# A change to a kernel

A Trainium2 kernel in raw Bass. Each change is traced through the code before it is run; then its result is given, and at the end why.

## The inputs

The reference program's inputs, by name, type and shape:

~~~text
x: float32 [16, 112, 256]
ctx_1024: float32 [16, 375, 256]
mask_Bx1xSxS2_ff1: float32 [16, 1, 112, 375]
g_xattn: float32 [2]
g_ffn: float32 [2]
L0_xattn_Wq: float32 [256, 1024]
L0_xattn_Wk: float32 [256, 1024]
L0_xattn_Wv: float32 [256, 1024]
L0_xattn_Wo: float32 [1024, 256]
L0_xattn_bo: float32 [256]
L0_ffn_w_gate: float32 [768, 256]
L0_ffn_w_up: float32 [768, 256]
L0_ffn_w_down: float32 [256, 768]
L1_xattn_wq_w: float32 [256, 256]
L1_xattn_wq_b: float32 [256]
L1_xattn_wk_w: float32 [256, 256]
L1_xattn_wk_b: float32 [256]
L1_xattn_wv_w: float32 [256, 256]
L1_xattn_wv_b: float32 [256]
L1_xattn_wo_w: float32 [256, 256]
L1_xattn_wo_b: float32 [256]
L1_ffn_norm_weight: float32 [256]
L1_ffn_router_w: float32 [8, 256]
L1_ffn_sw1: float32 [256, 1024]
L1_ffn_sb1: float32 [1024]
L1_ffn_sw2: float32 [1024, 256]
L1_ffn_sb2: float32 [256]
L1_ffn_ew1: float32 [8, 256, 1024]
L1_ffn_eb1: float32 [8, 1024]
L1_ffn_ew2: float32 [8, 1024, 256]
L1_ffn_eb2: float32 [8, 256]
~~~

## The kernel

This version passes the check below. Parts that the changes do not touch are left out, as marked.

~~~python
import concourse.bass as bass
from concourse import mybir
from contextlib import ExitStack
F32 = mybir.dt.float32
F16 = mybir.dt.float16
U32 = mybir.dt.uint32
I32 = mybir.dt.int32
ALU = mybir.AluOpType
ACT = mybir.ActivationFunctionType
AX = mybir.AxisListType
B, S, D, NC = 16, 112, 256, 375
T = B * S
KD = D // 128
NKV, KV = 3, 125
H = 16
# ... lines 16 to 22 left out
E = 8
# ... lines 24 to 29 left out
GW = TG * S
NP = H // 2
# ... lines 32 to 35 left out
def wait(eng, sem, n):
    if not (isinstance(n, int) and n <= 0):
        eng.wait_ge(sem, n)
class Chain:
    def __init__(self, eng, sem):
        self.eng, self.sem, self.n = eng, sem, 0
    def __call__(self, instruction):
        self.n += 1
        instruction.then_inc(self.sem, 1)
        self.eng.wait_ge(self.sem, self.n)
# ... lines 46 to 59 left out
def setup_phase(nc, A, x_res, ident32, ident16, gates, tanh_g):
    with ExitStack() as ctx:
# ... lines 62 to 66 left out
        def _(sp):
            sp.dma_start(x_res[:], A["x"].rearrange("(t p) d -> p t d", p=S)).then_inc(x_in, 16)
# ... lines 69 to 83 left out
def norm_phase(nc, tag, x_res, ident32, xh, xl, n_out=None, rms_w=None, quant=None):
    with ExitStack() as ctx:
# ... lines 86 to 96 left out
        chain, var_ready, std_ready = sem(f"{tag}_chain"), sem(f"{tag}_var_ready"), sem(f"{tag}_std_ready")
# ... lines 98 to 103 left out
        def _(dve):
            link = Chain(dve, chain)
# ... lines 106 to 126 left out
            statistics(x_res, 1e-5, False)
            for t in range(B):
                last = nc.vector.tensor_scalar(xn[:, t, :], x_res[:, t, :], mv[:, t, 0:1], rstd[:, t:t + 1],
# ... lines 130 to 154 left out
        def _(pool):
            if quant is not None:
                pool.wait_ge(amax_part, 1)
                nc.gpsimd.partition_all_reduce(amax[:, 1:2], amax[:, 0:1], 128,
                                               bass.bass_isa.ReduceOp.max).then_inc(amax_all, 1)
# ... lines 160 to 207 left out
def products(nc, out, pairs):
    n = len(pairs)
    for i, (wh, wl, mh, ml) in enumerate(pairs):
        nc.tensor.matmul(out, wh, mh, start=(i == 0), stop=False)
        nc.tensor.matmul(out, wh, ml, start=False, stop=False)
        last = nc.tensor.matmul(out, wl, mh, start=False, stop=(i == n - 1))
    return last
def attention0_phase(nc, A, x_res, xh, xl, ident32, ident16, tanh_g):
    SC = float(DH0) ** -0.5 / (WS * WS)
    with ExitStack() as ctx:
# ... lines 218 to 229 left out
        gate = sb("a0_gate", [S, 1])
        ctx32 = sb("a0_ctx32", [128, KD, NC])
        ch, cl = sb("a0_ch", [128, KD, NC], F16), sb("a0_cl", [128, KD, NC], F16)
        ks = sb("a0_ks", [128, H, NC], F16)
        qs = sb("a0_qs", [128, H, 2, S], F16)
# ... lines 235 to 239 left out
        rsum, rinv = sb("a0_rsum", [S, H]), sb("a0_rinv", [S, H])
        on = sb("a0_on", [S, IN0])
        oth, otl = sb("a0_oth", [128, CK0, S], F16), sb("a0_otl", [128, CK0, S], F16)
        ps_s = ps("a0_ps_s", [128, 2, 512])
        ps_t = ps("a0_ps_t", [128, 2, 1024], F16)
        ps_o = ps("a0_ps_o", [128, 2, 512])
        ps_j = ps("a0_ps_j", [128, 2, 512])
        names = ("ctx_in", "bo_in", "pt_zeroed", "ctx_hi", "ctx_lo", "scored", "max_ready", "exp_done", "ph_done",
                 "pl_done", "p_transposed", "pt_ready", "pv_done", "job_done", "job_hi", "job_lo", "o_ready",
                 "wo_done", "x_done", "chain", "p_chain")
# ... lines 250 to 310 stand in the diff
            sp.dma_start(ctx32[:], A["ctxT"][:, :, 0:NC].rearrange("k p n -> p k n")).then_inc(ctx_in, 16)
            with sp.Fori(1, B) as b:
                sp.wait_ge(ctx_lo, b)
                sp.dma_start(ctx32[:], A["ctxT"][:, :, bass.ds(b * NC, NC)].rearrange("k p n -> p k n")
                             ).then_inc(ctx_in, 16)
        @block.tensor
        def _(pe):
            def project(name, bank, b_q):
                if name[0] == "V":
                    c, t = int(name[1]), int(name[2])
                    last = products(nc, ps_j[0:KV, bank, :], [
                        (ch[:, k, t * KV:(t + 1) * KV], cl[:, k, t * KV:(t + 1) * KV],
                         wv[:, 0, k, c * 512:(c + 1) * 512], wv[:, 1, k, c * 512:(c + 1) * 512])
                        for k in range(KD)])
                elif name[0] == "K":
                    p = int(name[1])
                    last = products(nc, ps_j[:, bank, 0:NC], [
                        (wk[:, 0, k, p * 128:(p + 1) * 128], wk[:, 1, k, p * 128:(p + 1) * 128],
                         ch[:, k, :], cl[:, k, :]) for k in range(KD)])
                elif name[0] == "Q":
                    for i in range(4):
                        p = 4 * int(name[1]) + i
                        last = products(nc, ps_j[:, bank, i * S:(i + 1) * S], [
                            (wq[:, 0, k, p * 128:(p + 1) * 128], wq[:, 1, k, p * 128:(p + 1) * 128],
                             xh[:, k, bass.ds(b_q * S, S)], xl[:, k, bass.ds(b_q * S, S)]) for k in range(KD)])
                else:
                    for i in range(4):
                        k = 4 * int(name[2]) + i
# ... lines 339 to 368 stand in the diff
                                    mm = nc.tensor.transpose(ps_t[0:KV, i, c:c + S],
                                                             src[:, arg % 4, i, t * KV:(t + 1) * KV],
                                                             ident16[0:S, 0:S])
                            mm.then_inc(p_transposed, 1)
# ... lines 373 to 385 stand in the diff
                                (pt[:, h % 4, 0, t, :], pt[:, h % 4, 1, t, :], vh[:, t, hc], vl[:, t, hc])
# ... lines 387 to 405 stand in the diff
                wait(act, ctx_in, 16 * b + 16)
                nc.scalar.activation(ch[:], ctx32[:], ACT.Copy).then_inc(ctx_hi, 1)
            def evacuate(name, bank, number):
                wait(act, job_done, number + 1)
                if name[0] == "V":
                    c, t = int(name[1]), int(name[2])
                    last = nc.scalar.activation(vh[:, t, c * 512:(c + 1) * 512], ps_j[0:KV, bank, :], ACT.Copy)
                elif name[0] == "K":
                    p = int(name[1])
                    for i in range(2):
                        r = slice(64 * i, 64 * i + 64)
                        last = nc.scalar.activation(ks[r, 2 * p + i, :], ps_j[r, bank, 0:NC], ACT.Copy)
                elif name[0] == "Q":
                    p = int(name[1])
                    for i in range(2):
                        r = slice(64 * i, 64 * i + 64)
                        last = nc.scalar.activation(
                            qs[r, 8 * p + i:8 * p + 8:2, 0, :],
                            ps_j[r, bank, 0:4 * S].rearrange("p (h s) -> p h s", h=4), ACT.Copy)
                else:
                    k = 4 * int(name[2])
                    last = nc.scalar.activation(flat(oth[:, k:k + 4, :]), ps_j[:, bank, 0:4 * S], ACT.Copy)
                last.then_inc(job_hi, 1)
# ... lines 429 to 458 stand in the diff
                pool.wait_ge(ph_done, b * NP + (p + 1))
                nc.gpsimd.tensor_tensor(pl[:, p % 4, :, :], p32[:, p % 2, :, :], ph[:, p % 4, :, :],
                                        ALU.subtract).then_inc(pl_done, 1)
            nc.gpsimd.memset(pt[:], 0.0).then_inc(pt_zeroed, 1)
            with pool.Fori(0, B) as b:
                for p in range(NP):
                    low(b, p)
        @block.vector
        def _(dve):
            link = Chain(dve, chain)
            wait(dve, bo_in, 16)
            nc.vector.tensor_copy(gate[:], tanh_g[0:S, 0:1])
            link(nc.vector.tensor_scalar(bo_g[:], bo[:], tanh_g[0:S, 0:1], None, ALU.mult))
            link(nc.vector.tensor_scalar(gate[:], tanh_g[0:S, 0:1], 1.0 / (WS * WS), None, ALU.mult))
            def split_context(b):
                wait(dve, ctx_hi, b + 1)
                nc.vector.tensor_tensor(cl[:], ctx32[:], ch[:], ALU.subtract).then_inc(ctx_lo, 1)
            def evacuate(name, bank, number, dup_wait):
                wait(dve, job_hi, number + 1)
# ... lines 478 to 481 left out
                elif name[0] == "K":
# ... lines 483 to 499 left out
                        hh = slice(8 * p + i, 8 * p + 8, 2)
                        last = nc.vector.tensor_copy(qs[o, hh, :, :], qs[r, hh, :, :])
                else:
                    k = 4 * int(name[2])
                    last = nc.vector.tensor_tensor(flat(otl[:, k:k + 4, :]), ps_j[:, bank, 0:4 * S],
                                                   flat(oth[:, k:k + 4, :]), ALU.subtract)
# ... lines 506 to 526 stand in the diff
                                                ).then_inc(max_ready, 1)
# ... lines 528 to 535 stand in the diff
                            ).then_inc(pt_ready, 1)
                    elif what == "C":
# ... lines 538 to 561 stand in the diff
        wup, wgt = (sb(f"f0_{n}", [128, 2, KD, FF0], F16) for n in ("wup", "wgt"))
        wdn = sb("f0_wdn", [128, 2, OC0, D], F16)
        quantise_weights(nc, A, wup, wgt, wdn, ident32)
        U, G = sb("f0_U", [128, OC0, T]), sb("f0_G", [128, OC0, T])
        sg_t = sb("f0_sig", [128, 2, T])
        m_c = sb("f0_mc", [128, 1])
        mx = sb("f0_mx", [128, 8])
# ... lines 569 to 573 left out
        names = ("job_done", "copied", "reduced", "mx_part", "mx_all", "chain", "scal", "g_rounded", "g_int", "sig_done",
                 "u_rounded", "t_done", "g2_rounded", "w_done", "o_rounded", "o_split", "down_done", "x_done")
        (job_done, copied, reduced, mx_part, mx_all, chain, scal, g_rounded, g_int, sig_done, u_rounded, t_done,
         g2_rounded, w_done, o_rounded, o_split, down_done, x_done) = (sem(f"f0_{n}") for n in names)
# ... lines 578 to 581 left out
        def _(pe):
            def group(g):
                for j in range(NJ):
                    w, o = (wup, wgt)[j // OC0], j % OC0
                    wait(pe, copied, g * NJ + (j - 5))
                    mm = products(nc, pj[:, j % 6, 0:GW], [
                        (w[:, 0, k, o * 128:(o + 1) * 128], w[:, 1, k, o * 128:(o + 1) * 128],
                         xh[:, k, bass.ds(g * GW, GW)], xl[:, k, bass.ds(g * GW, GW)]) for k in range(KD)])
                    mm.then_inc(job_done, 1)
# ... lines 591 to 593 left out
            for t in range(B):
                g = t // TG
                pe.wait_ge(o_split, g + 1)
                if t >= 2:
                    pe.wait_ge(x_done, t - 1)
                i = t % TG
                mm = products(nc, po[0:S, t % 2, 0:D], [
                    (oh[:, g % 2, o, i * S:(i + 1) * S], ol[:, g % 2, o, i * S:(i + 1) * S],
                     wdn[:, 0, o, :], wdn[:, 1, o, :]) for o in range(OC0)])
                mm.then_inc(down_done, 1)
# ... lines 604 to 609 left out
        def _(act):
            with act.Fori(0, NG) as g:
                for j in range(NJ):
                    dst, o = (U, G)[j // OC0], j % OC0
                    act.wait_ge(job_done, g * NJ + (j + 1))
                    nc.scalar.activation(dst[:, o, bass.ds(g * GW, GW)], pj[:, j % 6, 0:GW], ACT.Copy
# ... lines 616 to 635 left out
        def _(pool):
            for n in range(3):
# ... lines 638 to 640 left out
                nc.gpsimd.partition_all_reduce(am[:, c:c + k], mx[:, c:c + k], 128, bass.bass_isa.ReduceOp.max
# ... lines 642 to 650 left out
        def add_down(dve, g, gate):
            for t in range(g * TG, (g + 1) * TG):
                dve.wait_ge(down_done, t + 1)
                nc.vector.scalar_tensor_tensor(out=x_res[:, t, :], in0=po[0:S, t % 2, 0:D], scalar=gate[:],
                                               in1=x_res[:, t, :], op0=ALU.mult, op1=ALU.add).then_inc(x_done, 1)
        @block.vector
        def _(dve):
            link = Chain(dve, chain)
            gmx = sb("f0_gmx", [128, NG, 2])
            omx = sb("f0_omx", [128, 2, OC0])
            gate = sb("f0_gate", [S, 1])
            nc.vector.memset(m_c[:], MAGIC)
            with dve.Fori(0, NG) as g:
                for i, src in enumerate((U, G)):
                    dve.wait_ge(copied, g * NJ + (i + 1) * OC0)
                    nc.vector.tensor_reduce(gmx[:, bass.ds(g, 1), i:i + 1].rearrange("p a b -> p (a b)"),
                                            src[:, :, bass.ds(g * GW, GW)], AX.XY, ALU.max,
# ... lines 668 to 704 left out
            link(nc.vector.tensor_scalar(gate[:], sc[0:S, 8:9], tanh_g[0:S, 2:3], KU, ALU.mult, ALU.mult))
            nc.vector.tensor_copy(sc[:, 11:12], sc[:, 10:11]).then_inc(scal, 1)
            for g in range(NG):
# ... lines 708 to 715 left out
                if g >= 1:
                    add_down(dve, g - 1, gate)
            add_down(dve, NG - 1, gate)
def quantise_weights(nc, A, wup, wgt, wdn, ident32):
    NU, ND = OC0 * D, KD * FF0
    NW = 2 * NU + ND
    with ExitStack() as ctx:
# ... lines 723 to 727 left out
        w_in, chain, ready, transposed, hi_done, lo_done = (sem(f"qw_{n}") for n in (
            "w_in", "chain", "ready", "transposed", "hi_done", "lo_done"))
        groups = []
        for m, dst in enumerate((wup, wgt)):
            for k in range(KD):
                for o0 in range(0, OC0, 3):
                    groups.append((dst, k, o0 * 128, [m * NU + o * D + k * 128 for o in range(o0, o0 + 3)]))
# ... lines 735 to 765 left out
        def _(pe):
            pe.wait_ge(ready, 1)
            for n, (dst, k, c0, srcs) in enumerate(groups):
                if n >= 4:
                    pe.wait_ge(lo_done, n - 3)
                for i, s in enumerate(srcs):
                    mm = nc.tensor.transpose(tp[:, n % 4, i * 128:(i + 1) * 128], q[:, s:s + 128], ident32[:])
                mm.then_inc(transposed, 1)
# ... lines 774 to 779 left out
def attention1_phase(nc, A, x_res, xh, xl, ident32, ident16, tanh_g):
# ... lines 781 to 783 left out
    with ExitStack() as ctx:
# ... lines 785 to 793 left out
        gate = sb("a1_gate", [S, 1])
# ... lines 795 to 812 left out
        ps_o = ps("a1_ps_o", [128, 512])
# ... lines 814 to 818 left out
        (small_in, mask_in, ctx_in, pt_zeroed, own_made, ctx_hi, ctx_lo, scored, masked, max_ready, exp_done,
         ph_done, pl_done, p_transposed, pt0_ready, pt1_ready, pv_done, job_done, job_hi, job_lo, qm_ready,
         o_ready, wo_done, x_done, chain, bias_ready) = (sem(f"a1_{n}") for n in names)
        def steps(engine, first, last):
# ... lines 823 to 852 left out
        FIRST = ["K0", "Q0", "K1", "Q1"]
# ... lines 854 to 858 left out
        def job_number(b, kind, name):
            if kind == "first":
                return len(FIRST) + jobs0.index(name)
            if kind == "tail":
                return N0 + (B - 2) * NJ + len(jobs_last)
            return b * NJ + (N0 - NJ + (jobs_last if kind == "last" else jobs).index(name))
        def bank_of(kind, name):
            return job_number(0 if kind == "mid" else B - 1, kind, name) % 2
        def walk(eng, engine, body):
            body(0, "first", steps(engine, True, False))
            with eng.Fori(1, B - 1) as b:
                body(b, "mid", steps(engine, False, False))
            body(B - 1, "last", steps(engine, False, True))
# ... lines 872 to 877 left out
        def _(sp):
# ... lines 879 to 882 left out
            with sp.Fori(1, B) as b:
                sp.wait_ge(ctx_lo, b)
# ... lines 885 to 887 left out
        def _(pe):
            def project(name, bank, b_next):
                i = int(name[1]) if name != "OT" else 0
                if name[0] == "V":
                    last = products(nc, ps_j[0:KV, bank, 0:D], [
                        (ch[:, k, i * KV:(i + 1) * KV], cl[:, k, i * KV:(i + 1) * KV], wv[:, 0, k, :], wv[:, 1, k, :])
                        for k in range(KD)])
                elif name[0] == "K":
                    last = products(nc, ps_j[:, bank, 0:NC], [
                        (wk[:, 0, k, i * 128:(i + 1) * 128], wk[:, 1, k, i * 128:(i + 1) * 128],
                         ch[:, k, :], cl[:, k, :]) for k in range(KD)])
                elif name[0] == "Q":
                    last = products(nc, ps_j[:, bank, 0:S], [
                        (wq[:, 0, k, i * 128:(i + 1) * 128], wq[:, 1, k, i * 128:(i + 1) * 128],
                         xh[:, k, bass.ds(b_next * S, S)], xl[:, k, bass.ds(b_next * S, S)]) for k in range(KD)])
                else:
                    for k in range(KD):
                        last = nc.tensor.transpose(ps_j[:, bank, k * S:(k + 1) * S], on[:, k * 128:(k + 1) * 128],
                                                   ident32[0:S, 0:S])
                last.then_inc(job_done, 1)
            wait(pe, ctx_lo, 1)
            for n, name in enumerate(FIRST):
                if n >= 2:
                    wait(pe, job_lo, n - 1)
                project(name, n % 2, 0)
            def body(b, kind, order):
                for what, arg in order:
                    bb = b - 1 if "'" in what else b
                    if what == "S":
                        if arg % 4 == 0:
                            wait(pe, qm_ready, b * 2 + (1 + arg // 4))
                            if kind == "first":
                                wait(pe, job_lo, 1 + 2 * (arg // 4))
                            elif arg == 0:
                                wait(pe, job_lo, b * NJ + (N0 - NJ))
                        for i in range(2):
                            h = 2 * arg + i
                            wait(pe, masked, b * NP + arg)
# ... lines 926 to 928 left out
                            last.then_inc(scored, 1)
                    elif what[0] == "T":
                        wait(pe, pl_done, bb * NP + (arg + 1))
                        for i in range(2):
                            wait(pe, (pt0_ready, pt1_ready)[i], bb * NP + arg)
                            for part, src in enumerate((ph, pl)):
                                for t in range(NKV):
                                    c = (part * NKV + t) * S
                                    mm = nc.tensor.transpose(ps_t[0:KV, i, c:c + S],
                                                             src[:, arg % 4, i, t * KV:(t + 1) * KV],
                                                             ident16[0:S, 0:S])
                            mm.then_inc(p_transposed, 1)
                    elif what[0] == "P":
                        if arg == 0:
                            wait(pe, job_lo, job_number(b, kind, "V2") + 1)
                            if kind != "first":
                                wait(pe, o_ready, b)
                        for i in range(2):
                            h = 2 * arg + i
                            wait(pe, (pt0_ready, pt1_ready)[i], bb * NP + (arg + 1))
                            hc = slice(h * DH1, (h + 1) * DH1)
                            mm = products(nc, ps_o[:, hc], [
                                (pt[:, h % 4, 0, t, :], pt[:, h % 4, 1, t, :], vh[:, t, hc], vl[:, t, hc])
                                for t in range(NKV)])
                            mm.then_inc(pv_done, 1)
                    elif what == "J":
                        n = job_number(b, kind, arg)
                        wait(pe, job_lo, n - 1)
                        if arg == "K0":
                            wait(pe, ctx_lo, b + 2)
                        if arg == "OT":
                            wait(pe, o_ready, b)
                        project(arg, bank_of(kind, arg), b + 1)
                    elif what[0] == "W":
                        wait(pe, job_lo, job_number(b, kind, "OT") + 1)
                        if kind != "first":
                            wait(pe, x_done, b - 1)
                        mm = products(nc, ps_w[0:S, 0:D], [
                            (oth[:, k, :], otl[:, k, :], wo[:, 0, k, :], wo[:, 1, k, :]) for k in range(KD)])
                        mm.then_inc(wo_done, 1)
            walk(pe, "pe", body)
        @block.scalar
        def _(act):
# ... lines 972 to 977 left out
            def evacuate(name, bank, number, copies=None):
                wait(act, job_done, number + 1)
                i = int(name[1]) if name != "OT" else 0
                if name[0] == "V":
                    nc.scalar.activation(vh[:, i, :], ps_j[0:KV, bank, 0:D], ACT.Copy).then_inc(job_hi, 1)
                elif name[0] == "K":
                    nc.scalar.activation(kh[:, i, :], ps_j[:, bank, 0:NC], ACT.Identity, bias=bias[:, 1, i:i + 1]
                                         ).then_inc(job_hi, 1)
                elif name[0] == "Q":
                    if copies is not None:
                        wait(act, qm_ready, copies)
                    nc.scalar.activation(q2[:, i, 0, :], ps_j[:, bank, 0:S], ACT.Identity, bias=bias[:, 0, i:i + 1]
                                         ).then_inc(job_hi, 1)
                else:
                    for k in range(KD):
                        last = nc.scalar.activation(oth[:, k, :], ps_j[:, bank, k * S:(k + 1) * S], ACT.Identity,
                                                    bias=bias[:, 2, k:k + 1])
                    last.then_inc(job_hi, 1)
# ... lines 996 to 998 left out
            def body(b, kind, order):
                for what, arg in order:
                    bb = b - 1 if "'" in what else b
                    if what == "S":
                        wait(act, max_ready, b * NP + (arg + 1))
                        if not (kind == "first" and arg < 2):
                            wait(act, pl_done, b * NP + (arg - 1))
                        for i in range(2):
                            h = 2 * arg + i
                            nc.scalar.activation(p32[:, arg % 2, i, :], s2[:, arg % 2, i, :], ACT.Exp,
                                                 bias=nb[:, arg % 2, i:i + 1], scale=SC,
                                                 accum_out=rsum[:, bass.ds(b * H + h, 1)]).then_inc(exp_done, 1)
                    elif what == "H":
                        wait(act, exp_done, b * H + (2 * arg + 2))
                        if not (kind == "first" and arg < 4):
                            wait(act, p_transposed, b * H + 2 * (arg - 3))
                        nc.scalar.activation(ph[:, arg % 4, :, :], p32[:, arg % 2, :, :], ACT.Copy
                                             ).then_inc(ph_done, 1)
                    elif what[0] == "T":
                        h = 2 * arg + 1
                        wait(act, p_transposed, bb * H + (h + 1))
                        if not (kind == "first" and h < 4):
                            wait(act, pv_done, bb * H + (h - 3))
                        copy_probabilities(nc.scalar.copy, h, 1).then_inc(pt1_ready, 1)
                    elif what == "C":
                        wait(act, job_done, job_number(b, kind, "V2") + 1)
# ... lines 1025 to 1030 left out
        def _(pool):
# ... lines 1032 to 1040 left out
            def own_rows(g, number):
                wait(pool, job_lo, number + 1)
# ... lines 1043 to 1048 left out
            def body(b, kind, order):
                for what, arg in order:
                    if what == "S":
                        wait(pool, ph_done, b * NP + (arg + 1))
                        if not (kind == "first" and arg < 4):
                            wait(pool, p_transposed, b * H + 2 * (arg - 3))
                        nc.gpsimd.tensor_tensor(pl[:, arg % 4, :, :], p32[:, arg % 2, :, :], ph[:, arg % 4, :, :],
                                                ALU.subtract).then_inc(pl_done, 1)
                    elif arg in ("Q0", "Q1"):
                        g = int(arg[1])
                        wait(pool, scored, b * H + HG * (g + 1))
                        own_rows(g, job_number(b, kind, arg))
            walk(pool, "pool", body)
        @block.vector
        def _(dve):
# ... lines 1064 to 1067 left out
            def split_context(b):
                wait(dve, ctx_hi, b + 1)
                nc.vector.tensor_tensor(cl[:], ctx32[:], ch[:], ALU.subtract).then_inc(ctx_lo, 1)
# ... lines 1071 to 1073 left out
            def evacuate(name, bank, number):
                wait(dve, job_hi, number + 1)
                i = int(name[1]) if name != "OT" else 0
                if name[0] == "V":
                    last = nc.vector.tensor_tensor(vl[:, i, :], ps_j[0:KV, bank, 0:D], vh[:, i, :], ALU.subtract)
                elif name[0] == "K":
                    last = low(kl[:, i, :], ps_j[:, bank, 0:NC], bias[:, 1, i:i + 1], kh[:, i, :])
                elif name[0] == "Q":
                    last = low(q2[:, i, 1, :], ps_j[:, bank, 0:S], bias[:, 0, i:i + 1], q2[:, i, 0, :])
                else:
                    for k in range(KD):
                        last = low(otl[:, k, :], ps_j[:, bank, k * S:(k + 1) * S], bias[:, 2, k:k + 1], oth[:, k, :])
                last.then_inc(job_lo, 1)
# ... lines 1087 to 1091 left out
            n0 = link.n
# ... lines 1093 to 1096 left out
            def body(b, kind, order):
                c = 0
                def chained(instruction):
                    nonlocal c
                    c += 1
                    instruction.then_inc(chain, 1)
                    if kind == "first":
                        wait(dve, chain, n0 + c)
                    elif kind == "tail":
                        wait(dve, chain, n0 + c_first + (B - 2) * per + per + c)
                    else:
                        wait(dve, chain, b * per + (n0 + c_first - per + c))
                def first_probabilities(what, arg):
                    bb = b - 1 if "'" in what else b
                    h = 2 * arg
                    wait(dve, p_transposed, bb * H + (h + 1))
                    if not (kind == "first" and h < 4):
                        wait(dve, pv_done, bb * H + (h - 3))
                    copy_probabilities(nc.vector.tensor_copy, h, 0).then_inc(pt0_ready, 1)
                for what, arg, *between in order:
                    if what == "S":
                        wait(dve, scored, b * H + (2 * arg + 2))
                        mb = maskt[:, bass.ds(b, 1), :].to_broadcast([S, 2, NC])
                        ins = nc.vector.tensor_tensor(s1[:], ps_s[0:S, :, 0:NC], mb, ALU.mult)
# ... lines 1121 to 1127 left out
                        for i in range(2):
                            ins = nc.vector.tensor_tensor_reduce(
# ... lines 1130 to 1148 left out
                    elif what == "W'":
                        xb = x_res[:, bass.ds(b - 1, 1), :].rearrange("p a d -> p (a d)")
# ... lines 1151 to 1155 left out
def router_phase(nc, A, xh, xl, own_gate, slot_idx, tile_expert, tile_b1, wT, b2, xg, ident32, tanh_g):
    with ExitStack() as ctx:
# ... lines 1158 to 1172 left out
        before = sb("r_before", [S, 128], F16)
# ... lines 1174 to 1215 left out
        def _(pe):
            for t in range(B):
                tt = slice(t * S, (t + 1) * S)
                mm = products(nc, pr[0:S, t * E:(t + 1) * E], [
# ... lines 1220 to 1223 left out
            for i, m in enumerate((before, ones)):
                mm = nc.tensor.matmul(pc[:, i, 0:B * E], m[:], both[:].rearrange("p t e -> p (t e)"),
# ... lines 1226 to 1228 left out
            for t in range(B):
                mm = nc.tensor.transpose(pT[0:E, t // 4, (t % 4) * S:(t % 4 + 1) * S], wts[:, t, :],
# ... lines 1231 to 1318 left out
def shared_expert_phase(nc, A, x_res, xh, xl, norm, wh, wl, wT, b2, slot_idx, xg, tanh_g):
# ... lines 1320 to 1323 left out
    with ExitStack() as ctx:
        sb, ps, sem = make_allocators(nc, ctx)
        b1 = sb("s_b1", [128, HC1])
        gate = sb("s_gate", [S, 1])
# ... lines 1328 to 1432 left out
        def _(pe):
# ... lines 1434 to 1436 left out
            def second(g, j):
# ... lines 1438 to 1444 left out
                for i in range(TG):
                    ii, r = slice(i * S, (i + 1) * S), j % RING
                    for part, (a, b) in enumerate(((hh, w2h), (hh, w2l), (hl, w2h))):
                        mm = nc.tensor.matmul(p2[0:S, i, 0:D], a[:, r, ii], b[:, j, :], start=False,
# ... lines 1449 to 1466 left out
def routed_experts_phase(nc, x_res, wh, wl, own_gate, slot_idx, tile_expert, tile_b1, xg, yg, out, ident32):
    RT = 4
    with ExitStack() as ctx:
# ... lines 1470 to 1498 left out
        def _(sp):
# ... lines 1500 to 1503 left out
            def body(i, par):
                if given(i, 0, MAXT - 2):
                    load(i + 1, 1 - par)
# ... lines 1507 to 1512 left out
        def _(pe):
            wfh, wfl = (w[:].rearrange("p e n -> p (e n)") for w in (wh, wl))
            def transpose(i, par):
                pe.wait_ge(xt_in[par], 8 * (i - par) + 16)
                wait(pe, x_lo, i)
                for k in range(KD):
                    mm = nc.tensor.transpose(px[:, k * 128:(k + 1) * 128], xt32[:, par, k * 128:(k + 1) * 128],
# ... lines 1520 to 1522 left out
            def body(i, par):
                if given(i, 0, MAXT - 2):
                    transpose(i + 1, 1 - par)
                if given(i, 0, MAXT - 1):
                    e = pe.value_load(tile_expert[0:1, bass.ds(i, 1)], min_val=0, max_val=E - 1)
                    pe.wait_ge(x_lo, i + 1)
                    for j in range(HC1):
                        if j % 4 == 0:
                            wait(pe, biased, 2 * (i - 1) + (j // 4 - 1))
                        at = [e * WN + (k * FF1 + j * 128) for k in range(KD)]
                        mm = products(nc, p1[:, 2 * par + j // 4, (j % 4) * 128:(j % 4 + 1) * 128], [
                            (wfh[:, bass.ds(at[k], 128)], wfl[:, bass.ds(at[k], 128)],
                             xth[:, par, k * 128:(k + 1) * 128], xtl[:, par, k * 128:(k + 1) * 128])
                            for k in range(KD)])
                        if j % 4 == 3:
                            mm.then_inc(up_done, 1)
                if given(i, 1, MAXT):
                    e = pe.value_load(tile_expert[0:1, bass.ds(i - 1, 1)], min_val=0, max_val=E - 1)
                    wait(pe, y_ready, i - 2)
                    pe.wait_ge(h_lo, 2 * i)
                    q = 1 - par
                    products(nc, p2[:, q, 0:D], [
                        (hh[:, q, j * 128:(j + 1) * 128], hl[:, q, j * 128:(j + 1) * 128],
                         wfh[:, bass.ds(e * WN + (W1N + j * D), D)], wfl[:, bass.ds(e * WN + (W1N + j * D), D)])
                        for j in range(HC1)]).then_inc(down_done, 1)
            walk(pe, body)
        @block.scalar
        def _(act):
# ... lines 1551 to 1555 left out
            def body(i, par):
                if given(i, 0, MAXT - 2):
                    split_x(i + 1, 1 - par)
                if given(i, 0, MAXT - 1):
                    for c in range(2):
                        n = i * 2 + c
                        act.wait_ge(biased, n + 1)
                        wait(act, h_lo, n - 1)
                        nc.scalar.activation(h32[:, c, :], hb[:, c, :], ACT.Relu, scale=1.0 / WS
                                             ).then_inc(relu_done, 1)
                        act.wait_ge(relu_done, n + 1)
                        wait(act, down_done, i - 1)
                        nc.scalar.activation(hh[:, par, c * 512:(c + 1) * 512], h32[:, c, :], ACT.Copy
                                             ).then_inc(h_hi, 1)
            walk(act, body)
        @block.vector
        def _(dve):
# ... lines 1573 to 1576 left out
            def body(i, par):
# ... lines 1578 to 1602 left out
            for t in range(B):
                dve.wait_ge(got[t % RT], 32 * (t // RT + 1))
                for i in range(2):
                    ins = nc.vector.scalar_tensor_tensor(out=x_res[:, t, :], in0=yt[:, t % RT, i, :],
# ... lines 1607 to 1613 left out
        def _(pool):
            def body(i, par):
                if given(i, 1, MAXT):
                    pool.wait_ge(y_ready, i)
                    nc.gpsimd.dma_start(yg[bass.ds((i - 1) * 128, 128), :], y[:, 1 - par, :]
                                        ).then_inc(y_outs[1 - par], 16)
# ... lines 1620 to 1628 left out
def moe_phase(nc, A, x_res, xh, xl, ident32, tanh_g, xg, yg, out):
    with ExitStack() as ctx:
# ... lines 1631 to 1637 left out
        with ExitStack() as c2:
            norm = c2.enter_context(nc.sbuf_tensor("norm", [S, B, D], F32))
            with ExitStack() as c3:
                rms_w = c3.enter_context(nc.sbuf_tensor("rms_w", [S, D], F32))
                w_in = c3.enter_context(nc.semaphore("rms_in"))
# ... lines 1643 to 1651 left out
def program(nc, A, out, phases="0ABCD"):
    with ExitStack() as ctx:
        sb, ps, sem = make_allocators(nc, ctx)
        x_res = sb("x_res", [S, B, D])
# ... lines 1656 to 1716 left out
~~~

## The check

Each version is built for the chip and then run in the instruction-level simulator with its race detector on. The run must end, and the outputs must be finite and agree with the reference within bounds. A version can fail by a data race, a semaphore race, a deadlock, NaN or inf, wrong values, a read of memory that it has not written, or a refusal by the build. The simulator fills memory that was never written with NaN and refuses most reads of bytes that still belong to an earlier tile.

## Change 1, to the kernel above

~~~diff
--- before.py
+++ after.py
@@ -250,61 +250,65 @@
         (ctx_in, bo_in, pt_zeroed, ctx_hi, ctx_lo, scored, max_ready, exp_done, ph_done, pl_done, p_transposed,
          pt_ready, pv_done, job_done, job_hi, job_lo, o_ready, wo_done, x_done, chain, p_chain) = (
             sem(f"a0_{n}") for n in names)
-        FIRST = ["V00", "V01", "V02"] + [f"K{p}" for p in range(NP)] + ["Q0", "Q1"]
-        BODY = ["V10", "V11", "V12", "K0", "K1", "K2", "K3", "Q0", "K4", "K5", "K6", "K7", "Q1",
-                "V00", "V01", "OT0", "OT1", "V02"]
-        LAST = ["V10", "V11", "V12", "OT0", "OT1"]
+        FIRST = ["K0", "K1", "K2", "K3", "K4", "K5", "Q0"]
+        JOBS = [["K6", "V00"], ["K7", "V01"], ["V02", "V10"], ["V11", "Q1", "OT0"], ["V12", "OT1"], ["K0"],
+                ["K1", "K2", "Q0"], ["K3", "K4", "K5"]]
+        BODY = [n for js in JOBS for n in js]
+        NEXT = BODY.index("K0")
+        NEXTS, LASTS = BODY[NEXT:], ("OT0", "OT1")
         block = ctx.enter_context(nc.Block())
-        def order(engine, last):
+        def order(engine, b):
+            first, last, drain = b == 0, b == B - 1, b == B
             out, late = [], []
-            for p in range(NP + 3):
-                js = []
-                if p == 0:
-                    js = ["V10", "V11"]
-                if p == 1:
-                    js = ["V12"]
-                if 2 <= p < NP + 2 and not last:
-                    js = [f"K{p - 2}"] + ["Q0"] * (p == 5) + ["Q1"] * (p == 9)
-                if p == NP + 2 and not last:
-                    js = ["V00"]
-                js = [("J", n) for n in js]
-                if p < NP:
-                    out.append(("S", p))
-                if engine == "act":
-                    out += js + [("H", p)] * (p < NP)
-                if engine == "dve" and p < 2:
-                    out += js
-                if p == 1 and not last:
-                    out += [("J", "V12"), ("C", None)] if engine == "pe" else [("C", None)]
-                elif engine == "pe" and p < 2:
-                    out += js
-                if 2 <= p < NP + 2:
-                    out.append(("T", p - 2))
-                if engine == "pe" and p >= 2:
-                    out += js
-                if engine == "dve" and p >= 2:
-                    out += late
-                    late = js
-                if p >= 3:
-                    out.append(("P", p - 3))
-                if p == 7:
-                    out.append(("O", 0))
-            if engine == "dve":
-                out += late
-            out.append(("O", 1))
-            out += [("J", n) for n in (["OT0", "OT1"] if last else ["V01", "OT0", "OT1", "V02"])]
-            out.append(("W", None))
+            for p in range(NP):
+                js = [("J", n, 0) for n in JOBS[p]
+                      if not (first and n in LASTS) and not (last and n in NEXTS) and (not drain or n in LASTS)]
+                now = [("S", p, 0)] if not drain else []
+                if engine == "dve":
+                    if p == 0 and not first:
+                        late = [("J", n, -1) for n in JOBS[-1][-2:]] if not drain else []
+                    now += [("O", 1, -1)] * (p == 3 and not first) + [("O", 0, 0)] * (p == 7 and not drain)
+                    now += late + [("W", None, -1)] * (p == 6 and not first)
+                if p < 3 and not first and engine == "pe":
+                    now.append(("P", p + NP - 3, -1))
+                elif p >= 3 and not drain and engine == "pe":
+                    now.append(("P", p - 3, 0))
+                if engine in ("pe", "dve"):
+                    if p < 2 and not first:
+                        now.append(("T", p + NP - 2, -1))
+                    elif p >= 2 and not drain:
+                        now.append(("T", p - 2, 0))
+                if engine == "pe" and p == 5 and not first:
+                    now.append(("W", None, -1))
+                if engine == "act" and not drain:
+                    now.append(("H", p, 0))
+                if engine == "dve":
+                    now, late = now + js[:-2], js[-2:]
+                else:
+                    now += js
+                if p == 4 and not last and not drain and engine != "pe":
+                    now.append(("C", None, 0))
+                out += now
             return out
-        def batches(eng, body):
-            body(0, False)
+        def batches(eng, engine, body):
+            body(0, order(engine, 0))
             with eng.Fori(1, B - 1) as b:
-                body(b, False)
-            body(B - 1, True)
-        def job_number(b, last, name):
-            return b * len(BODY) + (len(FIRST) + (LAST if last else BODY).index(name))
-        def job_bank(last, name):
-            n = len(FIRST) + (LAST if last else BODY).index(name)
-            return ((B - 1) * len(BODY) + n if last else n) % 2
+                body(b, order(engine, 1))
+            body(B - 1, order(engine, B - 1))
+            body(B, order(engine, B))
+        def number(b, name):
+            if isinstance(b, int) and b < 1:
+                if name in NEXTS:
+                    return (FIRST.index(name) if b < 0 else
+                            len(FIRST) - len(LASTS) + BODY.index(name))
+                return len(FIRST) + [n for n in BODY if n not in LASTS].index(name)
+            if isinstance(b, int) and b == B:
+                return B * len(BODY) + (len(FIRST) - len(LASTS) - (len(BODY) - NEXT)) + LASTS.index(name)
+            return b * len(BODY) + (len(FIRST) - len(LASTS) + BODY.index(name))
+        def bank_of(b, name):
+            if isinstance(b, int):
+                return number(b, name) % 2
+            return (len(FIRST) - len(LASTS) + BODY.index(name)) % 2
         @block.sync
         def _(sp):
             sp.dma_start(bo[:], A["L0_xattn_bo"].partition_broadcast(S)).then_inc(bo_in, 16)
@@ -339,30 +343,30 @@
                         last = nc.tensor.transpose(ps_j[:, bank, i * S:(i + 1) * S], on[:, k * 128:(k + 1) * 128],
                                                    ident32[0:S, 0:S])
                 last.then_inc(job_done, 1)
+            pe.wait_ge(ctx_lo, 1)
             for n, name in enumerate(FIRST):
-                if n == 0:
-                    wait(pe, ctx_lo, 1)
-                if n >= 2:
-                    wait(pe, job_lo, n - 1)
+                wait(pe, job_lo, n - 1)
                 project(name, n % 2, 0)
-            wait(pe, job_lo, len(FIRST))
-            def body(b, last):
-                for what, arg in order("pe", last):
+            def body(b, steps):
+                for what, arg, off in steps:
+                    bb = b + off
                     if what == "S":
+                        if arg in (0, 3, 5):
+                            pe.wait_ge(job_lo, number(b - 1, "Q0" if arg == 0 else f"K{arg}") + 1)
+                        if arg in (4, 6, 7):
+                            pe.wait_ge(job_lo, number(b, "Q1" if arg == 4 else f"K{arg}") + 1)
                         for i in range(2):
                             h = 2 * arg + i
-                            if arg == 0 and i == 0:
-                                wait(pe, job_lo, b * len(BODY) + (len(FIRST) - (len(BODY) - BODY.index("V00"))))
-                            wait(pe, exp_done, b * H + max(h - 1, 0))
+                            wait(pe, exp_done, b * H + (h - 1))
                             for part in range(2):
                                 mm = nc.tensor.matmul(ps_s[0:S, i, 0:NC], qs[:, h, part, :], ks[:, h, :],
                                                       start=(part == 0), stop=(part == 1))
                             mm.then_inc(scored, 1)
                     elif what == "T":
-                        wait(pe, pl_done, b * NP + (arg + 1))
+                        pe.wait_ge(pl_done, bb * NP + (arg + 1))
                         for i in range(2):
                             h = 2 * arg + i
-                            wait(pe, pt_ready, b * H + max(h - 1, 0))
+                            wait(pe, pt_ready, bb * H + (h - 1))
                             for part, src in enumerate((ph, pl)):
                                 for t in range(NKV):
                                     c = (part * NKV + t) * S
@@ -373,13 +377,13 @@
                     elif what == "P":
                         for i in range(2):
                             h = 2 * arg + i
-                            wait(pe, pt_ready, b * H + (h + 1))
+                            pe.wait_ge(pt_ready, bb * H + (h + 1))
                             if h == 0:
-                                wait(pe, job_lo, b * len(BODY) + len(FIRST))
-                                wait(pe, o_ready, b * 2)
+                                pe.wait_ge(job_lo, number(b, "V02") + 1)
+                                wait(pe, o_ready, b * 2 - 1)
+                            if h == 8:
+                                pe.wait_ge(job_lo, number(b, "V12") + 1)
                                 wait(pe, x_done, b)
-                            if h == 8:
-                                wait(pe, job_lo, job_number(b, last, "V12") + 1)
                             c = (h % 8) * DH0
                             hc = slice(h * DH0, (h + 1) * DH0)
                             mm = products(nc, ps_o[:, h // 8, c:c + DH0], [
@@ -387,19 +391,18 @@
                                 for t in range(NKV)])
                             mm.then_inc(pv_done, 1)
                     elif what == "J":
-                        n = job_number(b, last, arg)
-                        wait(pe, job_lo, n - 1)
+                        wait(pe, job_lo, number(b, arg) - 1)
                         if arg == "K0":
-                            wait(pe, ctx_lo, b + 2)
-                        if arg == "OT0":
-                            wait(pe, o_ready, b * 2 + 2)
-                        project(arg, job_bank(last, arg), b + 1)
+                            pe.wait_ge(ctx_lo, b + 2)
+                        if arg in LASTS:
+                            pe.wait_ge(o_ready, b * 2 - (1 if arg == "OT0" else 0))
+                        project(arg, bank_of(b, arg), b + (1 if arg == "Q0" else 0))
                     elif what == "W":
-                        wait(pe, job_lo, job_number(b, last, "OT1") + 1)
-                        mm = products(nc, ps_o[0:S, 0, 0:D], [
+                        pe.wait_ge(job_lo, number(b, "OT1") + 1)
+                        mm = products(nc, ps_o[0:S, 1, 0:D], [
                             (oth[:, k, :], otl[:, k, :], wo[:, 0, k, :], wo[:, 1, k, :]) for k in range(CK0)])
                         mm.then_inc(wo_done, 1)
-            batches(pe, body)
+            batches(pe, "pe", body)
         @block.scalar
         def _(act):
             def split_context(b):
@@ -429,30 +432,27 @@
             split_context(0)
             for n, name in enumerate(FIRST):
                 evacuate(name, n % 2, n)
-            def body(b, last):
-                for what, arg in order("act", last):
+            def body(b, steps):
+                for what, arg, off in steps:
                     if what == "S":
-                        wait(act, max_ready, b * NP + (arg + 1))
-                        wait(act, pl_done, b * NP + max(arg - 1, 0))
+                        act.wait_ge(max_ready, b * NP + (arg + 1))
+                        wait(act, pl_done, b * NP + (arg - 1))
                         for i in range(2):
                             h = 2 * arg + i
                             nc.scalar.activation(p32[:, arg % 2, i, :], ps_s[0:S, i, 0:NC], ACT.Exp,
                                                  bias=nb[:, arg % 2, i:i + 1], scale=SC,
                                                  accum_out=rsum[:, h:h + 1]).then_inc(exp_done, 1)
                     elif what == "H":
-                        wait(act, exp_done, b * H + (2 * arg + 2))
-                        if arg >= 4:
-                            wait(act, p_transposed, b * H + 2 * (arg - 3))
-                        else:
-                            wait(act, p_transposed, b * H)
+                        act.wait_ge(exp_done, b * H + (2 * arg + 2))
+                        wait(act, p_transposed, b * H + 2 * (arg - 3))
                         nc.scalar.activation(ph[:, arg % 4, :, :], p32[:, arg % 2, :, :], ACT.Copy
                                              ).then_inc(ph_done, 1)
                     elif what == "C":
-                        wait(act, job_done, job_number(b, last, "V12") + 1)
+                        act.wait_ge(job_done, number(b, "V12") + 1)
                         split_context(b + 1)
                     elif what == "J":
-                        evacuate(arg, job_bank(last, arg), job_number(b, last, arg))
-            batches(act, body)
+                        evacuate(arg, bank_of(b, arg), number(b, arg))
+            batches(act, "act", body)
         @block.gpsimd
         def _(pool):
             def low(b, p):
@@ -506,21 +506,22 @@
                 last.then_inc(job_lo, 1)
             split_context(0)
             for n, name in enumerate(FIRST):
-                evacuate(name, n % 2, n, 1 + (name == "Q1"))
+                evacuate(name, n % 2, n, 1)
             wait(dve, pt_zeroed, 1)
             n0 = link.n
-            def body(b, last):
+            def body(b, steps):
                 c = 0
                 def chained(instruction):
                     nonlocal c
                     c += 1
                     instruction.then_inc(chain, 1)
-                    wait(dve, chain, b * (NP + 3) + (n0 + c))
-                for what, arg in order("dve", last):
+                    dve.wait_ge(chain, b * (NP + 3) + (n0 + c - (0 if isinstance(b, int) and b == 0 else 2)))
+                for what, arg, off in steps:
+                    bb = b + off
                     if what == "S":
                         for i in range(2):
                             h = 2 * arg + i
-                            wait(dve, scored, b * H + (h + 1))
+                            dve.wait_ge(scored, b * H + (h + 1))
                             ins = nc.vector.reduce_max(mx[:, arg % 2, i:i + 1], ps_s[0:S, i, 0:NC], AX.X)
                         chained(ins)
                         nc.vector.tensor_scalar(nb[:, arg % 2, :], mx[:, arg % 2, :], -SC, None, ALU.mult
@@ -528,8 +529,8 @@
                     elif what == "T":
                         for i in range(2):
                             h = 2 * arg + i
-                            wait(dve, p_transposed, b * H + (h + 1))
-                            wait(dve, pv_done, b * H + max(h - 3, 0))
+                            dve.wait_ge(p_transposed, bb * H + (h + 1))
+                            wait(dve, pv_done, bb * H + (h - 3))
                             nc.vector.tensor_copy(
                                 pt[:, h % 4, :, :, 0:S].rearrange("p a t s -> p (a t) s"),
                                 ps_t[0:KV, i, 0:2 * NKV * S].rearrange("p (a s) -> p a s", a=2 * NKV)
@@ -538,24 +539,22 @@
                         split_context(b + 1)
                     elif what == "O":
                         hh = slice(8 * arg, 8 * arg + 8)
-                        wait(dve, exp_done, b * H + 8 * arg + 8)
+                        dve.wait_ge(exp_done, bb * H + (8 * arg + 8))
                         chained(nc.vector.reciprocal(rinv[:, hh], rsum[:, hh]))
-                        wait(dve, pv_done, b * H + (8 * arg + 8))
+                        dve.wait_ge(pv_done, bb * H + (8 * arg + 8))
                         nc.vector.tensor_tensor(
                             on[:, 512 * arg:512 * arg + 512].rearrange("p (h d) -> p h d", h=8),
                             ps_o[0:S, arg, :].rearrange("p (h d) -> p h d", h=8),
                             rinv[:, hh].unsqueeze(2).to_broadcast([S, 8, DH0]), ALU.mult).then_inc(o_ready, 1)
                     elif what == "J":
-                        evacuate(arg, job_bank(last, arg), job_number(b, last, arg),
-                                 b * 2 + (3 + (arg == "Q1")))
+                        evacuate(arg, bank_of(bb, arg), number(bb, arg), b * 2 + (2 + (arg == "Q0")))
                     elif what == "W":
-                        xb = x_res[:, bass.ds(b, 1), :].rearrange("p a d -> p (a d)")
+                        xb = x_res[:, bass.ds(bb, 1), :].rearrange("p a d -> p (a d)")
                         chained(nc.vector.tensor_tensor(xb, xb, bo_g[:], ALU.add))
-                        wait(dve, wo_done, b + 1)
-                        ins = nc.vector.scalar_tensor_tensor(out=xb, in0=ps_o[0:S, 0, 0:D], scalar=gate[:],
-                                                             in1=xb, op0=ALU.mult, op1=ALU.add)
-                        ins.then_inc(x_done, 1)
-            batches(dve, body)
+                        dve.wait_ge(wo_done, b)
+                        nc.vector.scalar_tensor_tensor(out=xb, in0=ps_o[0:S, 1, 0:D], scalar=gate[:],
+                                                       in1=xb, op0=ALU.mult, op1=ALU.add).then_inc(x_done, 1)
+            batches(dve, "dve", body)
 def feed_forward0_phase(nc, A, x_res, xh, xl, sx, ident32, tanh_g):
     with ExitStack() as ctx:
         sb, ps, sem = make_allocators(nc, ctx)
~~~

### Trace

1. Hunks in the diff's order.
 - Job tables: FIRST becomes K0..K5, Q0. JOBS spreads 18 jobs over 8 pair steps. `order` now takes `b` and gives steps with an offset, plus a drain pass at b=16. `number` and `bank_of` replace `job_number` and `job_bank`.
 - PE: new `job_lo` waits before S(0,3,4,5,6,7). P, T and W of the batch before run inside the next batch. W moves to `ps_o` bank 1.
 - ACT: same steps with the new numbers. C moves to p=4.
 - DVE: the last two jobs of each pair step go into `late`. Chain counts lose 2 after batch 0. `bb` is used for T, O, J and W.

2. Job numbers. BODY is K6,V00,K7,V01,V02,V10,V11,Q1,OT0,V12,OT1,K0,K1,K2,Q0,K3,K4,K5, so NEXT=11.
 - Batch 0 drops OT0 and OT1. K6=7, V00=8, K7=9, V01=10, V02=11, V10=12, V11=13, Q1=14, V12=15, then K0=7-2+11=16 up to K5=22.
 - Batch 1: K6=18+5=23, which follows 22.
 - Batch 15: K6=275, OT1=285. Drain: OT0=288-2=286, OT1=287.
 - The numbering is contiguous, and in the Fori the bank is (5+index)%2, which agrees because 18 is even.

3. Does the chain count hold? Batch 0 has 8 S and one O, 9 links. Middle batches have 8 S, two O and one W, 11 links. `b * (NP + 3) + (n0 + c - 2)` gives n0+9+c at b=1, as required. Drain has O and W only: 16*11-2+c, and batches 0..15 total 9+15*11=174. Equal.

4. Is the job bank ring sound? `wait(pe, job_lo, number(b, arg) - 1)` for K6 (7) asks job_lo>=6, so job 5, the previous user of bank 1, has been evacuated. This closes for every job, since numbers and banks alternate.

5. Can C at p=4 overwrite `ch` or `cl` too early? ACT has `act.wait_ge(job_done, number(b, "V12") + 1)` before writing `ch`. V12 is the last reader of the old context on PE, and matmuls complete in program order by the Trainium skill's tensor engine page. DVE then waits on `ctx_hi` b+2 before writing `cl`. Closed by that `job_done` wait.

6. Batch 0 by hand, PE: 
 - p=0: S0 waits job_lo >= number(-1,"Q0")+1 = 7; J K6 waits 6, J V00 waits 7.
 - p=1: S1; K7 waits 8, V01 waits 9.
 - p=2: S2, T0; V02 waits 10, V10 waits 11.
 - p=3: S3 waits number(-1,"K3")+1 = 4; P0 waits job_lo>=12; T1; V11 waits 12, Q1 waits 13.
 - p=4: S4, where `if arg in (4, 6, 7): pe.wait_ge(job_lo, number(b, "Q1" if arg == 4 else f"K{arg}") + 1)` asks job_lo >= 15.

7. Batch 0 by hand, DVE. Job_lo is 7 after FIRST. `now` starts with S, then comes `now += late + ...`, then T, then `now, late = now + js[:-2], js[-2:]`.
 - p=0: S0; js=[K6,V00] goes wholly to late.
 - p=1: S1, K6, V00; job_lo=9. Late=[K7,V01].
 - p=2: S2, K7, V01, T0; job_lo=11. Late=[V02,V10].
 - p=3: S3, V02, V10, T1; job_lo=13. JOBS[3] without OT0 is [V11,Q1], so js[:-2] is empty and late=[V11,Q1].
 - p=4: S4 first, then V11, Q1.

8. Do PE and DVE meet at p=4? DVE's S4 opens with `dve.wait_ge(scored, b * H + (h + 1))` = 9. Only PE's S4 makes the ninth increment of `scored`, since S0..S3 give 8. PE's S4 sits behind job_lo>=15. Increments 14 and 15 of `job_lo` are DVE's evacuations of V11 and Q1, which stand behind DVE's S4. PE waits at 13 of 15 and DVE waits at 8 of 9, so there is a cycle.

9. Could another engine raise either semaphore? `last.then_inc(job_lo, 1)` is in DVE's `evacuate` alone, and `.then_inc(scored, 1)` is in PE's S step alone. ACT's p=3 work (S3, H3, V11, Q1) finishes and brings job_hi to 15, but its S4 waits for max_ready 5 from DVE. Pool needs ph_done 5. Neither breaks the cycle.

10. Is the S4 wait reached on every run? It is plain code in `body(0, order(engine, 0))`, with no data dependence. A middle batch would be caught too: js=[V11,Q1,OT0] gives js[:-2]=[V11], leaving Q1 in late after S4.

11. Do the neighbouring waits have the same fault?
 - S5 needs K5 of the batch before, which DVE does at p=0.
 - S6 needs K6 and S7 needs K7, done at p=1 and p=2.
 - S0 needs Q0, which is late from p=6 and so done at p=7.
 Only S4 is tight: Q1 sits one pair step too late for a deferred evacuation.

12. Is there an earlier race in p=0..3 of batch 0? `ps_s` halves are guarded by exp_done h-1. `ps_t` halves are guarded by pt_ready h-1. P0 waits for V02's `job_lo` 12, which DVE supplies after S3, and its T1 is not needed for P0. `ph` slots 0..3 are fresh. The V writes have no earlier readers. Most of the Q and K lines in DVE's `evacuate`, the wait before the Q duplication among them, are left out, so nothing is concluded from them. No fault is seen before p=4.

13. Weighing: numbering, banks, chain counts and context reuse hold. The PE-DVE cycle at S4 of batch 0 is certain on every schedule and is met before any drain or `ps_o` bank 1 question arises. The forecast is a hang: PE at job_lo>=15, DVE at scored>=9.

Verdict before the run: it deadlocks (chance of passing: 2 in 100).

### Result

The version deadlocked.

~~~text
DeadlockException: Deadlock detected!
simulate(): machine quiescent with 14 timeline(s) still parked — deadlock:
  Core 0: PE waits for DVE, DVE waits for PE.
  The program has branches, so an instruction said to be still to come may never run.
  Core 0: PE is stuck at I-553 (EventSemaphore, just before kernel.py:362): a0_job_lo (Sem133) is 13 and must be >= 15. DVE I-2601 (TensorTensor, kernel.py:481) would add 1, but comes 3 instructions after I-2595, where DVE is stuck; 40 more instructions would add to it.
  Core 0: DVE is
~~~

## Trying a fix

Step 8 found this: PE's "a0_job_lo (Sem133) is 13 and must be >= 15" is S4 waiting for Q1. The line for DVE is cut. `Q1` must be evacuated before DVE's S4 in every batch; moving it one pair step earlier does that and keeps deferral.

~~~diff
--- before.py
+++ after.py
@@ -252,5 +252,5 @@
             sem(f"a0_{n}") for n in names)
         FIRST = ["K0", "K1", "K2", "K3", "K4", "K5", "Q0"]
-        JOBS = [["K6", "V00"], ["K7", "V01"], ["V02", "V10"], ["V11", "Q1", "OT0"], ["V12", "OT1"], ["K0"],
+        JOBS = [["K6", "V00"], ["K7", "V01"], ["V02", "V10", "Q1"], ["V11", "OT0"], ["V12", "OT1"], ["K0"],
                 ["K1", "K2", "Q0"], ["K3", "K4", "K5"]]
         BODY = [n for js in JOBS for n in js]
~~~

In batch 0 `Q1` becomes job 13, so PE's S4 asks for 14. DVE evacuates V02 at p=2 and V10 and Q1 after S3, reaching 14 before its S4. Numbers and banks follow `BODY`, and Q1 still precedes Q0 for `dup_wait`. `qs` heads 8 to 15 were last read by the previous S7. The later batches, the drain and the left-out duplication lines are the remaining risk; a pass is likely. Chance of passing: 84 in 100.

The patched version passed the check.

The pass confirms that batch 0 gets past S4 and that all sixteen batches and the drain finish (not run on a chip). The patch cures the fault: Q1's evacuation now comes before DVE's own S4, and no wait was loosened. It gives up the deferral of V02, which DVE now evacuates in its own pair step, p=2; V11 is now deferred in every batch, where before only batch 0 deferred it. The left-out duplication lines, which the forecast left as a risk, brought no failure.

## Why change 1 failed

The deciding rule is the one that the message shows: an engine's stream stops at an unmet wait, so its later increments do not come while it stands there. The first kernel also deferred DVE's jobs through `late`, but PE's S took a `job_lo` wait only at head 0, for jobs evacuated in the batch before. The Trainium skill's hang page lists unsatisfiable waits as a cause, so a chip would hang too (not run).

The trace in hindsight. The forecast was right. Steps 7 and 8 decided it, by listing DVE's order by hand and setting it against PE's wait. Step 10's middle-batch case was not reached by the failing run, but the code gives the same cycle there. Step 12 set the left-out Q and K lines aside. The patched version ran them with Q1 one step earlier and passed, and its numbering, banks and chain counts follow the same formulas as those in steps 2 to 4.

To carry over. When a software pipeline defers part of one engine's jobs to the next step, list that engine's real order and check that each job another engine waits for comes before any wait of the deferring engine for an increment that the other engine makes only after its own wait. A wait for an increment made earlier does no harm.
